# A change to a kernel

A Trainium2 kernel in Tile. Each change is traced through the code before it is run; then its result is given, and at the end why.

## The inputs

From the reference program:

~~~python
kernel_name = 'mk_macaron_d2_jaxref_r8_f7df9a'
~~~

The reference program's inputs, by name, type and shape:

~~~text
L0_attn_x: float32 [2, 1024, 256]
L0_attn_ln1_g: float32 [256]
L0_attn_ln1_b: float32 [256]
L0_attn_ln2_g: float32 [256]
L0_attn_ln2_b: float32 [256]
L0_attn_tm_decay: float32 [256]
L0_attn_tm_first: float32 [256]
L0_attn_tm_mk: float32 [1, 1, 256]
L0_attn_tm_mv: float32 [1, 1, 256]
L0_attn_tm_mr: float32 [1, 1, 256]
L0_attn_Wk: float32 [256, 256]
L0_attn_Wv: float32 [256, 256]
L0_attn_Wr: float32 [256, 256]
L0_attn_Wo: float32 [256, 256]
L0_attn_cm_mk: float32 [1, 1, 256]
L0_attn_cm_mr: float32 [1, 1, 256]
L0_attn_Wkey: float32 [1024, 256]
L0_attn_Wval: float32 [256, 1024]
L0_attn_Wcr: float32 [256, 256]
L0_ffn_gate_w: float32 [256, 8]
L0_ffn_w_gate: float32 [8, 256, 176]
L0_ffn_w_up: float32 [8, 256, 176]
L0_ffn_w_down: float32 [8, 176, 256]
L0_ffn_sw_gate: float32 [256, 352]
L0_ffn_sw_up: float32 [256, 352]
L0_ffn_sw_down: float32 [352, 256]
L1_attn_W_in: float32 [768, 256]
L1_attn_b_in: float32 [768]
L1_attn_W_out: float32 [256, 256]
L1_attn_b_out: float32 [256]
L1_ffn_gate_w: float32 [256, 32]
L1_ffn_wg: float32 [32, 256, 96]
L1_ffn_wu: float32 [32, 256, 96]
L1_ffn_wd: float32 [32, 96, 256]
L1_ffn_sg: float32 [256, 192]
L1_ffn_su: float32 [256, 192]
L1_ffn_sd: float32 [192, 256]
~~~

## The kernel

This version passes the check below. Parts that the changes do not touch are left out, as marked.

~~~python
from contextlib import ExitStack
import concourse.bass as bass
import concourse.tile as tile
from concourse import mybir
from concourse._compat import with_exitstack
from concourse.masks import make_identity, make_upper_triangular
F32 = mybir.dt.float32
I32 = mybir.dt.int32
AF = mybir.ActivationFunctionType
ALU = mybir.AluOpType
AX = mybir.AxisListType
P = 128
D = 256
DC = D // P
BATCH, SEQ = 2, 1024
NTOK = BATCH * SEQ
NT = NTOK // P
BT = 4
TB = BT * P
NB = NTOK // TB
TPB = SEQ // P
EPS = 1e-5
# ... lines 23 to 41 stand in the diff
def macaron_kernel(ctx: ExitStack, tc: tile.TileContext, a: dict, out: bass.AP):
    nc = tc.nc
    const = ctx.enter_context(tc.tile_pool(name="const", bufs=1))
    xpool = ctx.enter_context(tc.tile_pool(name="x", bufs=1))
    work = ctx.enter_context(tc.tile_pool(name="work", bufs=2))
    small = ctx.enter_context(tc.tile_pool(name="small", bufs=2))
    psum = ctx.enter_context(
        tc.tile_pool(name="psum", bufs=2, space=bass.MemoryType.PSUM)
    )
    def bank(tag, name):
        return psum.tile([P, TB], F32, tag=tag, name=name)
    ident = const.tile([P, P], F32, name="ident")
    make_identity(nc, ident)
    eps = const.tile([P, 1], F32, name="eps")
    nc.gpsimd.memset(eps, EPS)
    ones = const.tile([P, 1], F32, name="ones")
    nc.gpsimd.memset(ones, 1.0)
    SYNC = mybir.DependencyInfo(mybir.DependencyClass.Sync, mybir.DependencyReason.DATA)
    numbers_i = const.tile([P, P], I32, name="numbers_i")
    nc.gpsimd.iota(numbers_i, pattern=[[1, P]], base=0, channel_multiplier=0)
    numbers = const.tile([P, P], F32, name="numbers")
    nc.vector.tensor_copy(numbers, numbers_i)
    steps128 = const.tile([P, NT], F32, name="steps128")
    nc.vector.tensor_scalar(steps128, numbers[:, 0:NT], float(P), None, ALU.mult)
    before = const.tile([P, P], F32, name="before")
    make_upper_triangular(nc, before, 1.0, diag=False)
    every = const.tile([P, P], F32, name="every")
    nc.gpsimd.memset(every, 1.0)
    x = []
    for t in range(NT):
        xt = xpool.tile([P, D], F32, name=f"x{t}")
        x.append(xt)
# ... lines 74 to 131 stand in the diff
        nc.sync.dma_start(out=w, in_=a[name].rearrange("(c p) o -> p c o", p=P))
        return w
    def normalize(src, dst, n, name):
        mv = small.tile([P, n, 2], F32, tag="mv", name=f"mv_{name}")
        for i in range(n):
            st = small.tile([P, 6], F32, tag="st", name=f"st_{name}_{i}", bufs=4)
            nc.vector.bn_stats(st, src[i])
            nc.vector.bn_aggr(mv[:, i, :], st)
        rstd = small.tile([P, n], F32, tag="rstd", name=f"rstd_{name}")
        nc.scalar.activation(rstd, mv[:, :, 1], AF.Sqrt, bias=eps)
        nc.vector.reciprocal(rstd, rstd)
        for i in range(n):
            nc.vector.tensor_scalar(
                dst[i], src[i], mv[:, i, 0:1], rstd[:, i : i + 1], ALU.subtract, ALU.mult
            )
    def transposed(src, c, name):
        pt = bank("pt", f"pt_{name}_{c}")
        for i in range(BT):
            nc.tensor.transpose(
                pt[:, i * P : (i + 1) * P], src[i][:, c * P : (c + 1) * P], ident
            )
        return pt
    def quad(pool, tag, name, bufs=None):
        t = pool.tile([P, BT, D], F32, tag=tag, name=name, bufs=bufs)
        return [t[:, i, :] for i in range(BT)]
    def route(w, lg, name, taken=None, comb=None):
        E, K = w["E"], w["K"]
        S = E + 8 - K
        s = small.tile([P, BT, S], F32, tag="s", name=f"s_{name}")
        nc.gpsimd.memset(s, -1.0)
        sc = s[:, :, 0:E]
        if K == 2:
# ... lines 164 to 169 left out
            tot = small.tile([P, BT], F32, tag="tot", name=f"tot_{name}")
            nc.vector.tensor_reduce(tot, sc, AX.X, ALU.add)
            nc.vector.reciprocal(tot, tot)
            nc.vector.tensor_tensor(
                sc, sc, tot.unsqueeze(2).to_broadcast([P, BT, E]), ALU.mult
            )
        else:
            nc.scalar.activation(sc, lg, AF.Sigmoid)
        m8 = small.tile([P, BT, 8], F32, tag="m8", name=f"m8_{name}")
        for i in range(BT):
            nc.vector.max(m8[:, i, :], s[:, i, 0:E])
        nc.vector.memset(m8[:, :, K:8], -1.0)
        rest = small.tile([P, BT, S], F32, tag="rest", name=f"rest_{name}")
        for i in range(BT):
            nc.vector.match_replace(rest[:, i, :], m8[:, i, :], s[:, i, :], -2.0)
        if taken is None:
            taken = small.tile([P, BT, E], F32, tag="taken", name=f"taken_{name}")
        nc.vector.tensor_scalar(taken, rest[:, :, 0:E], -1.5, None, ALU.is_lt)
        if comb is None:
            comb = small.tile([P, BT, E], F32, tag="comb", name=f"comb_{name}")
        nc.vector.tensor_tensor(comb, sc, taken, ALU.mult)
        if K == 2:
            nc.vector.tensor_scalar(comb, comb, 0.5, None, ALU.mult)
        else:
            tot = small.tile([P, BT], F32, tag="tot", name=f"tot_{name}")
            nc.vector.tensor_reduce(tot, comb, AX.X, ALU.add)
            nc.vector.tensor_scalar(tot, tot, 1e-20, None, ALU.add)
            nc.vector.reciprocal(tot, tot)
            nc.vector.tensor_scalar(tot, tot, 0.5, None, ALU.mult)
            nc.vector.tensor_tensor(
# ... lines 200 to 307 stand in the diff
        C = -(-H // P)
        HP = H // C
        SH = 2 * H
        SU = -(-4 * H // TB)
        SC = -(-SH // P)
        rows = [(r, min(P, SH - r)) for r in range(0, SH, P)] if SH % P > 64 else [
            (k * (SH // SC), SH // SC) for k in range(SC)
        ]
        return dict(
            m,
            C=C,
            HP=HP,
            SH=SH,
            SU=SU,
# ... lines 322 to 337 stand in the diff
                    out=w["sgu"][:, c, :, z, :],
                    in_=a[f"{layer}_{k}"][c * P : (c + 1) * P, 0:SH].rearrange(
                        "p (u w) -> p u w", u=SU
                    ),
                )
        for k, (r, m) in enumerate(w["rows"]):
            nc.sync.dma_start(
                out=w["sdown"][0:m, k, :], in_=a[f"{layer}_down"][r : r + m, :]
            )
        if after_first is not None:
            after_first()
        step = E // pieces
        for lo in range(0, E, step):
            cols = slice(SH + lo * H, SH + (lo + step) * H)
            for z, k in enumerate(("gate", "up")):
                for c in range(DC):
                    nc.sync.dma_start(
                        out=w["gu"][:, c, lo : lo + step, z, :],
                        in_=a[f"{layer}_{k}"][c * P : (c + 1) * P, cols].rearrange(
# ... lines 357 to 379 stand in the diff
        taken = pool.tile([P, NT, E], F32, tag="taken", name=f"taken_{name}")
        comb = pool.tile([P, NT, E], F32, tag="comb", name=f"comb_{name}")
        xn = pool.tile([P, NT, D], F32, tag="xn", name=f"xn_{name}")
        xT = pool.tile([P, DC, NTOK], F32, tag="xT", name=f"xTs_{name}")
        def prep(b):
            sub = f"{name}_{b}"
            ts = slice(BT * b, BT * b + BT)
            xb = [xn[:, t, :] for t in range(BT * b, BT * b + BT)]
            normalize(x[ts], xb, BT, sub)
            for c in range(DC):
                nc.scalar.copy(xT[:, c, b * TB : (b + 1) * TB], transposed(xb, c, sub))
            lg = bank("pt", f"lg_{sub}")[:, 0 : BT * E].rearrange("p (t e) -> p t e", e=E)
            for i in range(BT):
                t = BT * b + i
                for c in range(DC):
                    nc.tensor.matmul(
                        lg[:, i, :],
                        xT[:, c, t * P : (t + 1) * P],
                        w["router"][:, c, :],
                        start=(c == 0),
                        stop=(c == DC - 1),
                    )
            route(w, lg, sub, taken[:, ts, :], comb[:, ts, :])
        for b in range(NB):
            prep(b)
        past = pool.tile([P, NT + 1, E], F32, tag="past", name=f"past_{name}")
        nc.vector.memset(past[:, 0, :], 0.0)
        for t in range(NT):
            nc.vector.tensor_tensor(past[:, t + 1, :], past[:, t, :], taken[:, t, :], ALU.add)
        pr = bank("pt", f"rank_{name}")[:, 0 : NT * E]
# ... lines 410 to 412 left out
        nc.tensor.matmul(
            pr, every, past[:, 0:NT, :].rearrange("p t e -> p (t e)"), start=False, stop=True
# ... lines 415 to 424 left out
        own = small.tile([P, E], F32, tag="own", name=f"own_{name}")
        nc.vector.tensor_reduce(own, over, AX.X, ALU.add)
        end, d = own, 1
        while d < E:
            nxt = small.tile([P, E], F32, tag="end", name=f"end_{name}_{d}")
            nc.vector.tensor_copy(nxt[:, 0:d], end[:, 0:d])
            nc.vector.tensor_tensor(nxt[:, d:E], end[:, d:E], end[:, 0 : E - d], ALU.add)
            end, d = nxt, 2 * d
        base = small.tile([P, E], F32, tag="base", name=f"base_{name}")
        nc.vector.tensor_tensor(base, end, own, ALU.subtract)
        nc.vector.tensor_scalar(base, base, float(P), 1.0, ALU.mult, ALU.add)
        slot = pool.tile([P, NT, E], F32, tag="slot", name=f"slot_{name}")
        nc.vector.tensor_tensor(
            slot,
            pr.rearrange("p (t e) -> p t e", e=E),
            base.unsqueeze(1).to_broadcast([P, NT, E]),
            ALU.add,
        )
        nc.vector.tensor_tensor(slot, slot, taken, ALU.mult)
        top = pool.tile([P, NT, 8], F32, tag="top", name=f"top_{name}")
        for t in range(NT):
            nc.vector.max(top[:, t, :], slot[:, t, :])
        idx = pool.tile([P, NT, K], I32, tag="idx", name=f"idx_{name}")
        nc.vector.tensor_scalar(idx, top[:, :, 0:K], -1.0, None, ALU.add)
        scattered = []
        for t in range(NT):
            for k in range(K):
                d = nc.gpsimd.indirect_dma_start(
                    out=xs,
                    out_offset=bass.IndirectOffsetOnAxis(ap=idx[:, t, k : k + 1], axis=0),
                    in_=xn[:, t, :],
                    in_offset=None,
# ... lines 457 to 464 stand in the diff
            cmp,
            end[0:1, :].unsqueeze(1).to_broadcast([1, NBLK, E]),
            numbers[0:1, 0:NBLK].unsqueeze(2).to_broadcast([1, NBLK, E]),
            ALU.is_le,
        )
        owner = small.tile([1, NBLK], F32, tag="owner", name=f"owner_{name}")
        nc.vector.tensor_reduce(owner, cmp, AX.X, ALU.add)
        who = pool.tile([1, NBLK], I32, tag="who", name=f"who_{name}")
        nc.vector.tensor_scalar(who, owner, float(E - 1), None, ALU.min)
        wk = pool.tile([P, NT, K], F32, tag="wk", name=f"wk_{name}")
        same = pool.tile([P, NT, E], F32, tag="same", name=f"same_{name}")
        for k in range(K):
            nc.vector.tensor_tensor(
                same, slot, top[:, :, k : k + 1].to_broadcast([P, NT, E]), ALU.is_equal
            )
            nc.vector.tensor_tensor(same, same, comb, ALU.mult)
            nc.vector.tensor_reduce(wk[:, :, k], same, AX.X, ALU.add)
        def gates(dst, pg, width, sub):
            g = work.tile([P, width], F32, tag="g", name=f"g_{sub}", bufs=4)
            nc.scalar.activation(g, pg[:, 0:width], AF.Silu)
            nc.vector.tensor_tensor(dst, g, pg[:, width : 2 * width], ALU.mult)
        def shared_hidden(t):
            h = work.tile([P, SH], F32, tag="h", name=f"h_{name}_{t}")
            W = SH // SU
            for u in range(SU):
                pg = bank("pa" if u % 2 == 0 else "pb", f"pg_{name}_{t}_{u}")[:, 0 : 2 * W]
                for c in range(DC):
                    nc.tensor.matmul(
                        pg,
                        xT[:, c, t * P : (t + 1) * P],
# ... lines 495 to 498 left out
                gates(h[:, u * W : (u + 1) * W], pg, W, f"{name}_{t}_{u}")
            return h
        def turn(h, pieces, sub):
            pt = bank("pt", f"ph_{sub}")
            n = len(pieces)
            hT = work.tile([P, n, P], F32, tag="hT", name=f"hT_{sub}", bufs=3)
            for k, (r, m) in enumerate(pieces):
                nc.tensor.transpose(pt[0:m, k * P : (k + 1) * P], h[:, r : r + m], ident)
            lo = 0
            while lo < n:
                hi = lo
# ... lines 510 to 515 left out
                lo = hi
            return hT
        hs, hTs = {}, {}
        for q in range(NT + 2):
# ... lines 520 to 523 left out
            if q >= 2:
                t = q - 2
                hT = hTs.pop(t)
                py = bank("py", f"py_{name}_{t}")[:, 0:D]
# ... lines 528 to 536 left out
        pieces = [(k * HP, HP) for k in range(C)]
        stored, xbs, xbTs, ws, bh, bhT = [], {}, {}, {}, {}, {}
        def fetch(b):
            xb = pool.tile([P, D], F32, tag="xb", name=f"xb_{name}_{b}", bufs=4)
            d = nc.sync.dma_start(out=xb, in_=xs[b * P : (b + 1) * P, :])
            for s in scattered:
                tc.add_manual_dep(d.ins, s.name, SYNC, reason="all tokens are at their slots")
            xbs[b] = xb
        def features(b):
            xb = xbs.pop(b)
# ... lines 547 to 554 left out
        def inner(b):
# ... lines 556 to 558 left out
            pg = bank("pa", f"pg_{name}_b{b}")[:, 0 : 2 * H]
# ... lines 560 to 570 left out
        def outward(b):
            hT, e = bhT.pop(b), ws.pop(b)
            py = bank("py", f"py_{name}_b{b}")[:, 0:D]
            for k in range(C):
                nc.tensor.matmul(
                    py,
                    hT[0:HP, k, :],
                    w["down"][:, bass.ds(e, 1), k, :].rearrange("p e d -> p (e d)"),
                    start=(k == 0),
                    stop=(k == C - 1),
                )
            yb = pool.tile([P, D], F32, tag="yb", name=f"yb_{name}_{b}", bufs=3)
            nc.vector.tensor_copy(yb, py)
            d = nc.sync.dma_start(out=ys[b * P : (b + 1) * P, :], in_=yb)
            stored.append(d.ins)
        for q in range(NBLK + 4):
            if q < NBLK:
                fetch(q)
            if 0 <= q - 1 < NBLK:
                features(q - 1)
            if 0 <= q - 2 < NBLK:
                inner(q - 2)
            if 0 <= q - 3 < NBLK:
                bhT[q - 3] = turn(bh.pop(q - 3), pieces, f"{name}_b{q - 3}")
            if q >= 4:
                outward(q - 4)
        for t in range(NT):
            for k in range(K):
                yk = pool.tile([P, D], F32, tag="yk", name=f"yk_{name}_{t}_{k}", bufs=6)
                d = nc.gpsimd.indirect_dma_start(
                    out=yk,
                    out_offset=None,
                    in_=ys,
                    in_offset=bass.IndirectOffsetOnAxis(ap=idx[:, t, k : k + 1], axis=0),
                    bounds_check=NBLK * P - 1,
                    oob_is_err=False,
                )
                for s in stored:
                    tc.add_manual_dep(d.ins, s.name, SYNC, reason="all blocks are done")
# ... lines 610 to 615 stand in the diff
            t = pool.tile([P, DC], F32, name=f"v_{v}")
            with nc.allow_non_contiguous_dma(reason="256 numbers, once"):
                nc.sync.dma_start(out=t, in_=a[v].rearrange("(c p) -> p c", p=P))
            rw[v] = t
            if "_m" in v:
                u = pool.tile([P, DC], F32, name=f"u_{v}")
                nc.vector.tensor_scalar(u, t, -1.0, 1.0, ALU.mult, ALU.add)
                rw[f"1-{v}"] = u
        for m in ("WkT", "WvT", "WrT", "WoT", "WcrT", "WkeyT", "WvalT"):
            rw[m] = load_square(pool, m)
    def shifted(src, g, bias, tag, b, before, name):
        n = quad(work, "xn", f"n_{name}", bufs=1)
        normalize(src, n, BT, name)
        hT = rw["pool"].tile([P, DC, TB + 1], F32, tag=tag, name=f"hT_{name}", bufs=2)
        if before is None:
            nc.gpsimd.memset(hT[:, :, 0:1], 0.0)
        else:
            nc.gpsimd.tensor_copy(hT[:, :, 0:1], before[:, :, TB : TB + 1])
        for c in range(DC):
            nc.scalar.activation(
                hT[:, c, 1 : TB + 1],
# ... lines 637 to 641 left out
        return hT
    def mixed(hT, v, tag, name):
        pool = rw["pool"]
        o = pool.tile([P, DC, TB], F32, tag=tag, name=f"{tag}_{name}", bufs=1)
        for c in range(DC):
            t = pool.tile([P, TB], F32, tag="mixt", name=f"mixt_{tag}_{name}_{c}", bufs=2)
# ... lines 648 to 661 left out
    def down(ps, src, i, w):
# ... lines 663 to 672 left out
    def time_mix_job(b):
        name = f"tm_{b}"
        xb = x[BT * b : BT * b + BT]
        def prep():
            xl = quad(rw["pool"], "xl", f"xl_{name}", bufs=3)
            normalize(xb, xl, BT, f"{name}_a")
            before = held[("h", b - 1)] if b * TB % SEQ else None
            held["h", b] = shifted(xl, rw["ln1_g"], rw["ln1_b"], "h1T", b, before, name)
            held["xl", b] = xl
        def main():
            pool = rw["pool"]
            hT, xl = held["h", b], held["xl", b]
            mk, mv, mr = (mixed(hT, f"tm_m{v}", f"m{v}", name) for v in "kvr")
            yield
            rv = pool.tile([P, DC, TB], F32, tag="rv", name=f"rv_{name}", bufs=1)
            for oc in range(DC):
                pk = bank("pa", f"pk_{name}_{oc}")
                pv = bank("pb", f"pv_{name}_{oc}")
                pr = bank("py", f"pr_{name}_{oc}")
                across(pk, rw["WkT"], oc, mk)
                across(pv, rw["WvT"], oc, mv)
                across(pr, rw["WrT"], oc, mr)
                ww = pool.tile([P, TB], F32, tag="ww", name=f"ww_{name}_{oc}", bufs=1)
                nc.scalar.activation(ww, pk, AF.Identity, bias=rw["tm_first"][:, oc : oc + 1])
                dp = pool.tile([P, TB], F32, tag="dp", name=f"dp_{name}_{oc}", bufs=1)
                nc.vector.scalar_tensor_tensor(dp, ww, -1e38, ww, ALU.max, ALU.subtract)
                e2 = pool.tile([P, TB], F32, tag="e2", name=f"e2_{name}_{oc}", bufs=1)
                nc.scalar.activation(e2, dp, AF.Exp, scale=-1.0)
                av = pool.tile([P, TB], F32, tag="av", name=f"av_{name}_{oc}", bufs=1)
                nc.vector.tensor_tensor(av, e2, pv, ALU.mult)
                nc.vector.reciprocal(e2, e2)
                nc.vector.tensor_tensor(av, av, e2, ALU.mult)
                sr = pool.tile([P, TB], F32, tag="sr", name=f"sr_{name}_{oc}", bufs=1)
                nc.scalar.activation(sr, pr, AF.Sigmoid)
                nc.vector.tensor_tensor(rv[:, oc, :], sr, av, ALU.mult)
                yield
            for i in range(BT):
                po = bank("py", f"po_{name}_{i}")[:, 0:D]
                down(po, rv, i, rw["WoT"])
                nc.vector.tensor_tensor(xl[i], po, xl[i], ALU.add)
            yield
        return prep, main
    def channel_mix_job(b):
        name = f"cm_{b}"
        xb = x[BT * b : BT * b + BT]
        def prep():
            before = held[("h2", b - 1)] if b * TB % SEQ else None
            held["h2", b] = shifted(
                held["xl", b], rw["ln2_g"], rw["ln2_b"], "h2T", b, before, name
            )
            for i in range(BT):
                nc.gpsimd.tensor_tensor(xb[i], xb[i], held["xl", b][i], ALU.add)
        def main():
            pool = rw["pool"]
            hT = held["h2", b]
            ck = mixed(hT, "cm_mk", "mk", name)
            cr = mixed(hT, "cm_mr", "mr", name)
            yield
            sk = pool.tile([P, FF // P, TB], F32, tag="sk", name=f"sk_{name}", bufs=1)
            for f in range(FF // P):
                pk = bank("pa", f"pkk_{name}_{f}")
                across(pk, rw["WkeyT"], f, ck)
                nc.scalar.activation(sk[:, f, :], pk, AF.Silu)
                yield
            for i in range(BT):
                pr = bank("pb", f"pcr_{name}_{i}")[:, 0:D]
                down(pr, cr, i, rw["WcrT"])
                sr = pool.tile([P, D], F32, tag="csr", name=f"csr_{name}_{i}", bufs=2)
                nc.scalar.activation(sr, pr, AF.Sigmoid)
                pv = bank("py", f"pkv_{name}_{i}")[:, 0:D]
                down(pv, sk, i, rw["WvalT"])
                nc.vector.tensor_tensor(sr, sr, pv, ALU.mult)
                nc.gpsimd.tensor_tensor(xb[i], xb[i], sr, ALU.add)
                yield
# ... lines 747 to 753 stand in the diff
            at[k] = pool.tile([P, n], F32, name=f"bc_{k}")
            nc.sync.dma_start(out=at[k], in_=a[k].partition_broadcast(P))
        for k in ("cos", "sin"):
            at[k] = pool.tile([P, TPB, ROT], F32, name=f"at_{k}")
            nc.sync.dma_start(out=at[k], in_=a[k].rearrange("(t p) f -> p t f", p=P))
    def qkv_job(s):
        name = f"at_{s}"
        xs = x[TPB * s : TPB * s + TPB]
        def prep():
            pool = at["pool"]
            xT = pool.tile([P, DC, SEQ], F32, tag="axT", name=f"axT_{name}", bufs=1)
            for g in range(TPB // BT):
                xg = xs[g * BT : g * BT + BT]
                xl = quad(work, "xn", f"axl_{name}_{g}", bufs=1)
                normalize(xg, xl, BT, f"{name}_{g}")
                for c in range(DC):
                    nc.scalar.copy(
                        xT[:, c, g * TB : (g + 1) * TB], transposed(xl, c, f"{name}_{g}")
                    )
                for i in range(BT):
                    nc.gpsimd.tensor_tensor(xg[i], xg[i], xl[i], ALU.add)
                    nc.gpsimd.tensor_tensor(xg[i], xg[i], at["b_out"], ALU.add)
            held["axT", s] = xT
        def main():
            pool = at["pool"]
            xT = held["axT", s]
            qT = pool.tile([P, DC, SEQ], F32, tag="qT", name=f"qT_{name}", bufs=2)
            acc = pool.tile([P, D], F32, tag="kvacc", name=f"kvacc_{name}", bufs=2)
            for t in range(TPB):
                pqk = bank("pa", f"pqk_{name}_{t}")
                pv = bank("pb", f"pav_{name}_{t}")[:, 0:D]
                for ps, cols in ((pqk, slice(0, 2 * D)), (pv, slice(2 * D, 3 * D))):
# ... lines 786 to 801 left out
                turned = turn.rearrange("p q (n two) -> p q n two", two=2)
# ... lines 803 to 833 left out
                pt = bank("py", f"pqT_{name}_{t}")
# ... lines 835 to 846 left out
    def attend_job(s):
        name = f"ao_{s}"
        xs = x[TPB * s : TPB * s + TPB]
        def prep():
            pool = at["pool"]
            wA = pool.tile([P, DC, D], F32, tag="wA", name=f"wA_{name}", bufs=2)
            pA = bank("pt", f"pA_{name}")
            A = small.tile([P, DC], F32, tag="A", name=f"A_{name}")
            for c in range(DC):
                nc.tensor.matmul(
                    pA[:, c : c + 1],
                    held["acc", s][:, c * P : (c + 1) * P],
                    ones,
                    start=True,
                    stop=True,
                )
            nc.vector.tensor_copy(A, pA[:, 0:DC])
            for c in range(DC):
                nc.vector.tensor_scalar(
                    wA[:, c, :], at["WoutT"][:, c, :], A[:, c : c + 1], None, ALU.mult
                )
            held["wA", s] = wA
        def main():
            for t in range(TPB):
                po = bank("py", f"po_{name}_{t}")[:, 0:D]
                down(po, held["qT", s], t, held["wA", s])
                nc.vector.tensor_tensor(xs[t], po, xs[t], ALU.add)
                yield
        return prep, main
    def run(jobs, first_prepared, then=None, at=1):
        if not first_prepared:
            jobs[0][0]()
        for j, (_, main) in enumerate(jobs):
            nxt = jobs[j + 1][0] if j + 1 < len(jobs) else then
            for n, _ in enumerate(main()):
                if nxt is not None and n == at:
                    nxt()
# ... lines 884 to 892 stand in the diff
    w0 = sparse_tiles(l0_pool, "L0")
# ... lines 894 to 904 stand in the diff
    for b in range(1, NB):
        rwkv += [time_mix_job(b), channel_mix_job(b - 1)]
    rwkv.append(channel_mix_job(NB - 1))
# ... lines 908 to 927 stand in the diff
    from concourse.bass_utils import run_bass_kernel_spmd
    i = {k: np.asarray(v) for k, v in inputs.items()}
    f32 = np.float32
    def experts(w):
        return w.transpose(1, 0, 2).reshape(w.shape[1], -1)
    arrays = {"x": i["L0_attn_x"].reshape(NTOK, D)}
    for layer, src, (g, u, d, sg, su, sd) in (
        ("L0", "L0_ffn_", ("w_gate", "w_up", "w_down", "sw_gate", "sw_up", "sw_down")),
        ("L1", "L1_ffn_", ("wg", "wu", "wd", "sg", "su", "sd")),
    ):
        w = {k: i[src + k] for k in (g, u, d, sg, su, sd)}
        arrays[f"{layer}_router"] = i[src + "gate_w"]
        arrays[f"{layer}_gate"] = np.concatenate([w[sg], experts(w[g])], axis=1)
        arrays[f"{layer}_up"] = np.concatenate([w[su], experts(w[u])], axis=1)
        arrays[f"{layer}_down"] = np.concatenate([w[sd], w[d].reshape(-1, D)], axis=0)
    for k in ("ln1_g", "ln1_b", "ln2_g", "ln2_b", "tm_first", "tm_mk", "tm_mv", "tm_mr", "cm_mk", "cm_mr"):
        arrays[k] = i[f"L0_attn_{k}"].reshape(D)
# ... lines 945 to 968 left out
~~~

## The check

Each version is built for the chip and then run in the instruction-level simulator with its race detector on. The run must end, and the outputs must be finite and agree with the reference within bounds. A version can fail by a data race, a semaphore race, a deadlock, NaN or inf, wrong values, a read of memory that it has not written, or a refusal by the build. The simulator fills memory that was never written with NaN and refuses most reads of bytes that still belong to an earlier tile. Tile gives a tile its slot at its first write; tiles of one tag take their slots in the order in which the code first writes them, while other ready work may be reordered; a deadlock over slots is found when the kernel is built. The race detector takes semaphore waits and drains, with what follows from them, as order. Queue order serves between TensorE's matmuls and transposes, except in the row-tile case below; on another engine it does not order a compute instruction's write after an earlier compute instruction's read, whatever the distance. It also counts as data races, when nothing orders them, two engines on one PSUM bank and 32-partition quadrant, reads included; two matmuls from different row tiles of one tiling mode into one bank and quadrant; and two Pool instructions in which different Q7 cores both read or both write the same 16 partitions, the cores being counted from each operand's start partition. A wait on an engine's compute instruction covers its earlier compute instructions. Most reads of SBUF or PSUM bytes last written under another tensor's name are refused, padding included.

## Change 1, to the kernel above

~~~diff
--- before.py
+++ after.py
@@ -23,19 +23,9 @@
 ROT = D // 2
 FF = 4 * D
 MOE = {
-    "L0": dict(E=8, K=2, H=176, per=1, shared=2),
-    "L1": dict(E=32, K=6, H=96, per=2, shared=1),
+    "L0": dict(E=8, K=2, H=176),
+    "L1": dict(E=32, K=6, H=96),
 }
-def moe_steps(m):
-    units = m["E"] // m["per"] + m["shared"]
-    edges = [0] + list(range(m["shared"], units + 1, 2))
-    steps, at = [], 0
-    for lo, hi in zip(edges, edges[1:]):
-        width = (hi - lo) * m["per"] * m["H"]
-        rows = [(at + r, min(P, width - r)) for r in range(0, width, P)]
-        steps.append((lo, hi - lo, rows))
-        at += width
-    return units, steps
 def moe_blocks(m):
     return (NTOK * m["K"] + m["E"] * (P - 1)) // P
 @with_exitstack
@@ -74,58 +64,6 @@
     def load_x(b):
         for t in range(BT * b, BT * b + BT):
             nc.sync.dma_start(out=x[t], in_=a["x"][t * P : (t + 1) * P, :])
-    def moe_tiles(pool, layer):
-        m = MOE[layer]
-        units, steps = moe_steps(m)
-        W = m["per"] * m["H"]
-        return dict(
-            m,
-            W=W,
-            steps=steps,
-            gu=pool.tile([P, DC, units, 2, W], F32, name=f"{layer}gu"),
-            router=pool.tile([P, DC, m["E"]], F32, name=f"{layer}router"),
-        )
-    def load_down(w, pool, layer):
-        steps = w["steps"]
-        w["down"] = pool.tile(
-            [P, sum(len(r) for _, _, r in steps), D], F32, name=f"{layer}down"
-        )
-        chunk = 0
-        for _, _, rows in steps:
-            full = sum(n == P for _, n in rows)
-            r0 = rows[0][0]
-            nc.sync.dma_start(
-                out=w["down"][:, chunk : chunk + full, :],
-                in_=a[f"{layer}_down"][r0 : r0 + full * P, :].rearrange(
-                    "(n p) d -> p n d", p=P
-                ),
-            )
-            if full < len(rows):
-                r, n = rows[-1]
-                nc.sync.dma_start(
-                    out=w["down"][0:n, chunk + full, :], in_=a[f"{layer}_down"][r : r + n, :]
-                )
-            chunk += len(rows)
-    def load_moe(w, layer, pieces):
-        nc.sync.dma_start(
-            out=w["router"], in_=a[f"{layer}_router"].rearrange("(c p) e -> p c e", p=P)
-        )
-        W, steps = w["W"], w["steps"]
-        per = -(-(len(steps) - 1) // pieces)
-        edges = [0, 1] + [min(len(steps), 1 + per * (i + 1)) for i in range(pieces)]
-        for lo, hi in zip(edges, edges[1:]):
-            some = steps[lo:hi]
-            if not some:
-                continue
-            u0, u1 = some[0][0], some[-1][0] + some[-1][1]
-            for z, k in enumerate(("gate", "up")):
-                for c in range(DC):
-                    nc.sync.dma_start(
-                        out=w["gu"][:, c, u0:u1, z, :],
-                        in_=a[f"{layer}_{k}"][c * P : (c + 1) * P, u0 * W : u1 * W].rearrange(
-                            "p (u w) -> p u w", w=W
-                        ),
-                    )
     def load_square(pool, name):
         rows, cols = a[name].shape
         w = pool.tile([P, rows // P, cols], F32, name=f"w_{name}")
@@ -200,108 +138,6 @@
                 comb, comb, tot.unsqueeze(2).to_broadcast([P, BT, E]), ALU.mult
             )
         return comb
-    def moe_job(layer, weights, b, nth, last=False):
-        name = f"{layer}_{nth}_{b}"
-        xb = x[BT * b : BT * b + BT]
-        kept = {}
-        def prep():
-            w = weights()
-            xn = quad(work, "xn", f"xn_{name}", bufs=1)
-            normalize(xb, xn, BT, name)
-            xT = work.tile([P, DC, TB], F32, tag="xT", name=f"xT_{name}")
-            for c in range(DC):
-                nc.scalar.copy(xT[:, c, :], transposed(xn, c, name))
-            E = w["E"]
-            lg = bank("pt", f"lg_{name}")[:, 0 : BT * E].rearrange("p (t e) -> p t e", e=E)
-            for i in range(BT):
-                for c in range(DC):
-                    nc.tensor.matmul(
-                        lg[:, i, :],
-                        xT[:, c, i * P : (i + 1) * P],
-                        w["router"][:, c, :],
-                        start=(c == 0),
-                        stop=(c == DC - 1),
-                    )
-            kept.update(w=w, xT=xT, comb=route(w, lg, name))
-        def main():
-            w, xT, comb = kept["w"], kept["xT"], kept["comb"]
-            W, H, per = w["W"], w["H"], w["per"]
-            todo = []
-            for i in range(BT):
-                chunk = 0
-                for s, (u0, n, rows) in enumerate(w["steps"]):
-                    todo.append((i, s, u0, n, rows, chunk))
-                    chunk += len(rows)
-            hs, hTs, pys = {}, {}, {}
-            def hidden(i, s, u0, n, rows, chunk):
-                h = work.tile([P, 2 * W], F32, tag="h", name=f"h_{name}_{i}_{s}")
-                for j in range(n):
-                    u = u0 + j
-                    pg = bank("pa" if j == 0 else "pb", f"pg_{name}_{i}_{u}")[:, 0 : 2 * W]
-                    for c in range(DC):
-                        nc.tensor.matmul(
-                            pg,
-                            xT[:, c, i * P : (i + 1) * P],
-                            w["gu"][:, c, u, :, :].rearrange("p z w -> p (z w)"),
-                            start=(c == 0),
-                            stop=(c == DC - 1),
-                        )
-                    g = work.tile([P, W], F32, tag="g", name=f"g_{name}_{i}_{u}", bufs=4)
-                    nc.scalar.activation(g, pg[:, 0:W], AF.Silu)
-                    for k in range(per):
-                        e = (u - w["shared"]) * per + k
-                        cols = slice(k * H, (k + 1) * H)
-                        nc.vector.scalar_tensor_tensor(
-                            h[:, j * W + k * H : j * W + (k + 1) * H],
-                            g[:, cols],
-                            0.5 if e < 0 else comb[:, i, e : e + 1],
-                            pg[:, W + k * H : W + (k + 1) * H],
-                            ALU.mult,
-                            ALU.mult,
-                        )
-                hs[i, s] = h
-            def turned(i, s, u0, n, rows, chunk):
-                h = hs.pop((i, s))
-                pt = bank("pt", f"ph_{name}_{i}_{s}")
-                hT = work.tile([P, 3 * P], F32, tag="hT", name=f"hT_{name}_{i}_{s}", bufs=3)
-                for k, (r, m) in enumerate(rows):
-                    nc.tensor.transpose(
-                        pt[0:m, k * P : (k + 1) * P], h[:, k * P : k * P + m], ident
-                    )
-                full = sum(m == P for _, m in rows)
-                nc.scalar.copy(hT[:, 0 : full * P], pt[:, 0 : full * P])
-                if full < len(rows):
-                    m = rows[-1][1]
-                    cols = slice(full * P, (full + 1) * P)
-                    nc.vector.tensor_copy(hT[0:m, cols], pt[0:m, cols])
-                hTs[i, s] = hT
-            def downward(i, s, u0, n, rows, chunk):
-                hT = hTs.pop((i, s))
-                if s == 0:
-                    pys[i] = bank("py", f"py_{name}_{i}")[:, 0:D]
-                final = s == len(w["steps"]) - 1
-                for k, (r, m) in enumerate(rows):
-                    nc.tensor.matmul(
-                        pys[i],
-                        hT[0:m, k * P : (k + 1) * P],
-                        w["down"][0:m, chunk + k, :],
-                        start=(s == 0 and k == 0),
-                        stop=(final and k == len(rows) - 1),
-                    )
-                if final:
-                    nc.vector.tensor_tensor(xb[i], pys[i], xb[i], ALU.add)
-                    if last:
-                        t = BT * b + i
-                        nc.sync.dma_start(out=out[t * P : (t + 1) * P, :], in_=xb[i])
-            for q in range(len(todo) + 2):
-                if q < len(todo):
-                    hidden(*todo[q])
-                if 0 <= q - 1 < len(todo):
-                    turned(*todo[q - 1])
-                if 0 <= q - 2:
-                    downward(*todo[q - 2])
-                yield
-        return prep, main
     def sparse_tiles(pool, layer):
         m = MOE[layer]
         E, H = m["E"], m["H"]
@@ -322,16 +158,17 @@
             rows=rows,
             blocks=moe_blocks(m),
             gu=pool.tile([P, DC, E, 2, H], F32, name=f"{layer}gu"),
-            down=pool.tile([HP, E, C, D], F32, name=f"{layer}down"),
             sgu=pool.tile([P, DC, SU, 2, SH // SU], F32, name=f"{layer}sgu"),
             sdown=pool.tile([P, SC, D], F32, name=f"{layer}sdown"),
             router=pool.tile([P, DC, E], F32, name=f"{layer}router"),
         )
-    def load_sparse(w, layer, pieces, after_first=None):
+    def load_sparse(w, layer, down_pool, pieces, after_first=None):
         nc.sync.dma_start(
             out=w["router"], in_=a[f"{layer}_router"].rearrange("(c p) e -> p c e", p=P)
         )
         SH, SU, H, E = w["SH"], w["SU"], w["H"], w["E"]
+        if down_pool is not None:
+            w["down"] = down_pool.tile([w["HP"], E, w["C"], D], F32, name=f"{layer}down")
         for z, k in enumerate(("gate", "up")):
             for c in range(DC):
                 nc.sync.dma_start(
@@ -357,23 +194,27 @@
                             "p (e h) -> p e h", h=H
                         ),
                     )
-            nc.sync.dma_start(
-                out=w["down"][:, lo : lo + step, :, :],
-                in_=a[f"{layer}_down"][cols, :].rearrange(
-                    "(e c p) d -> p e c d", c=w["C"], p=w["HP"]
-                ),
-            )
+            if down_pool is not None:
+                load_down(w, layer, lo, step)
+    def load_down(w, layer, lo, n):
+        cols = slice(w["SH"] + lo * w["H"], w["SH"] + (lo + n) * w["H"])
+        nc.sync.dma_start(
+            out=w["down"][:, lo : lo + n, :, :],
+            in_=a[f"{layer}_down"][cols, :].rearrange(
+                "(e c p) d -> p e c d", c=w["C"], p=w["HP"]
+            ),
+        )
     def fill_slots(xs, n):
-        zero = const.tile([P, D], F32, name=f"zero_{n}")
+        zero = const.tile([P, D], F32, tag="zero", name=f"zero_{n}")
         nc.gpsimd.memset(zero, 0.0)
         nc.sync.dma_start(
             out=xs.rearrange("(n p) d -> p n d", p=P),
             in_=zero.unsqueeze(1).to_broadcast([P, n, D]),
         )
-    def sparse_moe(layer, w, nth, xs, ys):
+    def sparse_moe(layer, w, nth, xs, ys, last=False):
         with tc.tile_pool(name=f"sorted_{layer}_{nth}", bufs=1) as pool:
-            sparse_pass(pool, layer, w, nth, xs, ys)
-    def sparse_pass(pool, layer, w, nth, xs, ys):
+            sparse_pass(pool, layer, w, nth, xs, ys, last)
+    def sparse_pass(pool, layer, w, nth, xs, ys, last):
         name = f"{layer}_{nth}"
         E, K, H, C, HP, NBLK = (w[k] for k in ("E", "K", "H", "C", "HP", "blocks"))
         SH, SU, rows = w["SH"], w["SU"], w["rows"]
@@ -457,8 +298,8 @@
                     bounds_check=NBLK * P - 1,
                     oob_is_err=False,
                 )
-                for other in scattered:
-                    tc.declare_no_dep(d.ins, other, reason="a slot is one pair's")
+                tc.declare_no_dep(d.ins, group=f"slots_{name}", reason="a slot is one pair's")
+                tc.add_to_no_dep_group(f"slots_{name}", d.ins)
                 scattered.append(d.ins)
         cmp = pool.tile([1, NBLK, E], F32, tag="cmp", name=f"cmp_{name}")
         nc.vector.tensor_tensor(
@@ -610,6 +451,8 @@
                 nc.vector.scalar_tensor_tensor(
                     x[t], yk, wk[:, t, k : k + 1], x[t], ALU.mult, ALU.add
                 )
+            if last:
+                nc.sync.dma_start(out=out[t * P : (t + 1) * P, :], in_=x[t])
     rw = {}
     def load_rwkv(pool):
         for v in ("ln1_g", "ln1_b", "ln2_g", "ln2_b", "tm_first", "tm_mk", "tm_mv", "tm_mr", "cm_mk", "cm_mr"):
@@ -747,7 +590,6 @@
         return prep, main
     at = {}
     def load_attention(pool):
-        at["pool"] = pool
         at["WinT"] = load_square(pool, "WinT")
         at["WoutT"] = load_square(pool, "WoutT")
         for k, n in (("b_in", 3 * D), ("b_out", D)):
@@ -884,9 +726,9 @@
                     nxt = None
             if nxt is not None:
                 nxt()
-    n0 = moe_blocks(MOE["L0"])
-    xs = tc.dram_tile([n0 * P, D], F32, name="xs")
-    ys = tc.dram_tile([n0 * P, D], F32, name="ys")
+    most = max(moe_blocks(m) for m in MOE.values())
+    xs = tc.dram_tile([most * P, D], F32, name="xs")
+    ys = tc.dram_tile([most * P, D], F32, name="ys")
     load_x(0)
     l0_stack = ExitStack()
     l0_pool = l0_stack.enter_context(tc.tile_pool(name="l0", bufs=1, side="right"))
@@ -894,11 +736,9 @@
     def rest_of_x():
         for b in range(1, NB):
             load_x(b)
-    load_sparse(w0, "L0", 4, after_first=rest_of_x)
-    fill_slots(xs, n0)
-    w1 = {}
-    ffn1a = [moe_job("L1", lambda: w1, b, 0) for b in range(NB)]
-    ffn1b = [moe_job("L1", lambda: w1, b, 1, last=True) for b in range(NB)]
+    load_sparse(w0, "L0", l0_pool, 4, after_first=rest_of_x)
+    n0 = moe_blocks(MOE["L0"])
+    fill_slots(xs[0 : n0 * P, :], n0)
     qkv = [qkv_job(s) for s in range(BATCH)]
     attend = [attend_job(s) for s in range(BATCH)]
     rwkv = [time_mix_job(0)]
@@ -908,20 +748,25 @@
     with tc.tile_pool(name="rwkvw", bufs=1) as weights:
         load_rwkv(weights)
         sparse_moe("L0", w0, 0, xs, ys)
+        fill_slots(xs[n0 * P :, :], most - n0)
         with tc.tile_pool(name="rwkv", bufs=1) as pool:
             rw["pool"] = pool
             run(rwkv, False)
     l1_pool = ctx.enter_context(tc.tile_pool(name="l1", bufs=1))
-    w1.update(moe_tiles(l1_pool, "L1"))
-    load_moe(w1, "L1", 4)
+    w1 = sparse_tiles(l1_pool, "L1")
+    load_sparse(w1, "L1", None, 4)
     sparse_moe("L0", w0, 1, xs, ys)
     l0_stack.close()
     at_pool = ctx.enter_context(tc.tile_pool(name="attention", bufs=1, side="right"))
-    load_down(w1, at_pool, "L1")
+    w1["down"] = at_pool.tile([w1["HP"], w1["E"], w1["C"], D], F32, name="L1down")
+    for lo in range(0, w1["E"], 8):
+        load_down(w1, "L1", lo, 8)
     load_attention(at_pool)
-    run(ffn1a, False, qkv[0][0], at=10)
-    run(qkv + attend, True, ffn1b[0][0])
-    run(ffn1b, True, at=10)
+    sparse_moe("L1", w1, 0, xs, ys)
+    with tc.tile_pool(name="attend", bufs=1) as pool:
+        at["pool"] = pool
+        run(qkv + attend, False)
+    sparse_moe("L1", w1, 1, xs, ys, last=True)
 def kernel(**inputs):
     import numpy as np
     import concourse.bacc as bacc
~~~

### Trace

1. Hunks in order.
- H1: drops `per`, `shared`, `moe_steps`.
- H2: drops `moe_tiles`, the old `load_down`, `load_moe`.
- H3: drops dense `moe_job` (work tags xT, h, g, hT; final store to `out`).
- H4: `down` leaves `sparse_tiles`; `load_sparse` gets `down_pool`.
- H5: new `load_down(w, layer, lo, n)`; `zero` gets tag "zero" in `const` (bufs=1); `last` flag.
- H6: scatter DMAs use a no-dep group `slots_{name}`.
- H7: store of `x[t]` to `out` when `last`.
- H8: `at["pool"]` is no longer the weight pool.
- H9: `xs`, `ys` sized to `most` blocks.
- H10: first fill covers `xs[0 : n0*P]`.
- H11: second fill of `xs[n0*P:]`; L1 runs through `sparse_moe`; `L1down` in `at_pool`; new pool "attend".

2. Numbers. L0 blocks: (4096 + 8·127)//128 = 5112//128 = 39. L1: (12288 + 32·127)//128 = 16352//128 = 127, so `most` = 127 and the second fill has n = 88. L1: C = 1, HP = 96, SH = 192, SU = ceil(384/512) = 1, SC = 2. SH % 128 = 64 is not > 64, so rows = [(0,96),(96,96)]. `load_down` with lo = 24, n = 8: rows 192+2304 to 192+3072 = 3264, i.e. SH + 32·96. The old layout, 17 units × 192 = 3264, agrees.

3. PSUM widths. `pr` is NT·E = 512 columns, exactly the bank. `lg` 128. Shared `pg` 2W = 384; block `pg` 2H = 192. The Trainium skill's "PSUM — Partial Sum Buffer" limits one matmul output to 512 fp32 columns; all are within it. In `lg`, the groups i = 0..3 close one after another in one bank: start of i+1 clears bits only after group i is complete, so data stay. `numbers[0:1, 0:NBLK]` needs 127 ≤ 128. `idx` takes `top[:, :, 0:6]` of 8.

4. Slots. Sum of ceil(count/128) over 32 experts is at most 127, so the top index is below 127·128, matching `bounds_check=NBLK * P - 1`. `max` over 32 slot values yields the six nonzero ones first, since `base` carries +1. Slots per pair are distinct. The lines forming `over` (415 to 424) are left out; a count is at most 2048 = 16 blocks for any E, matching `steps128` of NT columns. The prefix loop runs d = 1, 2, 4, 8, 16 with tag "end" at bufs=2: tile k reads tile k−1 and takes the slot of k−2, whose readers are finished. No cycle.

5. Is every byte of `xs` written before `fetch` reads it? Blocks 0..38 by the first fill, 39..126 by the second, same tensor name. L0 reads only 0..38. Padding rows in L1 hold finite leftovers of tokens from earlier passes or zeros. All 127 `ys` blocks are stored by `outward` before the gathers, with manual Sync edges `for s in stored`. L0 gathers read `in_=ys` with indices below 39·128, rows that L0 stored; rows 39.. are unwritten then but not addressed.

6. `zero` tag. `zero_39` and `zero_88` share one slot. The second memset waits for release of the first, whose only reader is the first fill DMA, which depends on nothing later. The read of `zero_88` follows its own memset over [P, D]. Descriptors: 128·88 rows of 1 KiB over 16 engines is 704 each, far under the 65,535 limit in the Trainium skill's "DMA: Bandwidth & Descriptors".

7. Ordering on `xs`. The second fill touches rows that L0 scatters do not reach; if Tile counts an indirect write as covering all of `xs`, it adds waits only. Scatter against scatter: each new one declares no dependence on the group, then joins it, which mirrors the removed loop; the group name includes layer and pass, so earlier passes are not exempted. Do L1 scatters follow the second fill and the previous pass's fetches? By data: a pass's scatters need `xn` from `x[t]`, which needs the previous gathers, which wait on all stores, which follow all fetches. That closes write-after-read on `xs` and likewise stores to `ys` after old gathers: every L1 store follows a fetch, which waits all 16·6 scatters, each behind an updated `x[t]`. For the second fill, only Tile's tracking of the DRAM tile orders it before L1 scatters and fetches; no exemption names it. Whether `declare_no_dep` accepts `group=`, the Trainium skill does not say.

8. SBUF per partition, phase L1 pass 0. const: ident, numbers_i, numbers, before, every 512 B each = 2560, zero 1024, small items about 200: about 4 KiB. x 16 KiB. l1: gu 2·32·2·96·4 = 49152, sgu 3072, sdown 2048, router 256 = 54528 B (53.3 KiB). attention: L1down 32768, WinT 6144, WoutT 2048, b_in 3072, b_out 1024, cos and sin 4096 each = 53248 B (52 KiB). sorted_L1: taken, comb, slot, same 2048 each = 8192, past 2176, xn 16384, xT 16384, top 512, idx 384, wk 384, cmp 127·32·4 = 16256, who 508, xb 4096, yb 3072, yk 6144 = about 74.5 KB (72.8 KiB), plus tiles in `features` (left out; an xbT of 1 KiB per buffer). work: xn 4096, g 4·704, h 2·1408, hT 3·1536 = 14336 B (14 KiB). Running sum: 4+16+53.3+52+72.8+14 = 212 KiB before `small` and hidden tiles.

9. Limit. The Trainium skill's "SBUF — State Buffer" gives 224 KiB active less 16 KiB scratch, about 208 KiB = 212992 B. Byte sum: const 2560+1024+64+8 = 3656; x 16384; l1 54528; attention 53248; work 14336; sorted 8192+2176+32768+512+384+384+16256+508+4096+3072+6144 = 74492. Total 216644 B, over by 3652 B. Rechecks: L0 has C = 2, HP = 88, SH = 352, SU = 2, rows three pieces (352 % 128 = 96), so hT is 3·512 = 1536 and h 1408; g width max(176, 192) gives 768·4 = 3072, slightly more. ROT = 128, so cos is 8·128·4 = 4096. `cmp` has one partition but its bytes are reserved on all 128. `small` adds s 34·4·4 = 544 ×2, rest the same, end, owner 508 ×2 and more: at least 4 KiB. All these pools are open together: l1 and attention are entered on `ctx`, work and small likewise. The total passes about 216 KiB, some 8 KiB above the usable figure, and under 224 only without the scratch.

10. Other phase. L0 pass 1: l0 holds gu 22528, down 16384, sgu 5632, sdown 3072; with l1 54.5 KB and sorted_L0 about 55 KB it totals near 195 KB and fits. The "attend" pool replaces sorted_L1 with axT 8 KiB, qT 16 KiB and smaller tiles, which fits.

11. Output. Each `x[t]` is stored after its six updates; Tile orders the DMA after the last vector write.

12. Weighing. No race or unwritten read shows in the printed lines. The sum in step 9 exceeds the usable SBUF from printed tiles alone when `sorted_L1_0` opens beside l1 and attention; allocation happens at build, before anything runs. The forecast is a refusal for lack of space; the doubt is the exact usable figure.

Verdict before the run: the build refuses it (chance of passing: 17 in 100).

### Result

The version was refused by the build.

~~~text
ValueError: Not enough space for pool "sorted_L1_0" with 76.75 kb per partition, max_allocated=0 in MemoryType.SB. There was 64.09375 kb per partition left
  Pool allocated at kernel.py:215
  line 811, in kernel: macaron_kernel(tc, aps, out)
~~~

## Trying a fix

Step 9 of the trace found this: `sorted_L1_0` asks 76.75 kb with 64.09375 kb left, so 12.65625 kb must go. `cmp` takes 16256 B. Its first write follows the last printed read of `xn` in program order, so both can share the 16384 B slot.

~~~diff
--- before.py
+++ after.py
@@ -302,5 +302,5 @@
                 tc.add_to_no_dep_group(f"slots_{name}", d.ins)
                 scattered.append(d.ins)
-        cmp = pool.tile([1, NBLK, E], F32, tag="cmp", name=f"cmp_{name}")
+        cmp = pool.tile([1, NBLK, E], F32, tag="xn", name=f"cmp_{name}")
         nc.vector.tensor_tensor(
             cmp,
~~~

The pool shrinks by 15.875 kb to 60.875 kb, 3.21875 kb under the space left. `cmp` now waits for the transposes and all scatters that read `xn`; none of them needs `cmp`, so no cycle arises, provided no left-out line reads `xn` later. The risks are a second fault behind the refusal: left-out tiles in "attend", the second fill of `xs`, or the order of the grouped scatters. These weigh moderately. Chance of passing: 70 in 100.

The patched version passed the check.

The figures 76.75 kb and 64.09375 kb come from the message, not from step 9, which found only that the total exceeds the usable space. The run confirms that the shared slot makes the pool fit and that the wait it adds builds without a deadlock; the patched version was not run on a chip. The patch cures the fault for the check: 15.875 kb are given back. It gives up any overlap of the `cmp` compare with the scatters that still read `xn`. Building `cmp` for part of the blocks at a time would be another place to mend.

## Why change 1 failed

The rule comes from the message: a pool must fit in the SBUF left per partition beside every pool still open. A one-partition tile is charged at its full free size on all partitions. What protected `cmp = pool.tile([1, NBLK, E], F32, ...)` before the change was its caller: only L0 ran `sparse_pass`, at 39·8·4 = 1248 B. With E = 32 and NBLK = 127 the same line grows thirteenfold.

On a chip. The build refuses this version, so no program exists and nothing reaches a chip.

The trace in hindsight. Steps 8 and 9 decided it: the byte sum 216644 against 212992 recounts correctly from the figures given. One figure is false: step 8 sizes `g` at 4·704 B, but L1's shared width of 192 makes it 4·768 B. Step 9 notes this without carrying it into the sum, which should be 256 B higher, 216900 B. The estimate "some 8 KiB above" was a floor that lacked the pool's tiles in left-out lines, `features` among them; the shortfall was 12.65625 KiB. The doubt on the usable figure is largely settled: 208 − 64.09 = 143.9 KiB in use fits the 142408 B of printed tiles plus a `small` pool of likely about 5 KiB. The patched version keeps the `group=` calls and builds, which closes the doubt in step 7. Step 4 rested on the left-out `over` lines. The reads and ordering of steps 5 and 7 have now run in the patched version, and the check found no fault there.

To carry over. When a routine is reused with more experts or blocks, recompute every tile whose shape multiplies those counts, one-partition tiles included at their full free size, and add the pool to all pools open at that point.
